# A change to a kernel

A Trainium2 kernel in raw Bass. Each change is traced through the code before it is run; then its result is given, and at the end why.

## The inputs

From the reference program:

~~~python
kernel_name = 'mk_seq_postln_d2_jaxref_r8_f1b0a7'
~~~

The reference program's inputs, by name, type and shape:

~~~text
L0_attn_x: float32 [8, 512, 128]
L0_attn_ln_w: float32 [128]
L0_attn_ln_b: float32 [128]
L0_attn_Wq: float32 [128, 64]
L0_attn_Wk: float32 [128, 64]
L0_attn_Wv: float32 [128, 128]
L0_attn_gk_w1: float32 [128, 16]
L0_attn_gk_w2: float32 [16, 64]
L0_attn_gk_b2: float32 [64]
L0_attn_Wg: float32 [128, 128]
L0_attn_rms_w: float32 [8]
L0_attn_Wo: float32 [128, 128]
L0_attn_W1: float32 [128, 256]
L0_attn_b1: float32 [256]
L0_attn_W2: float32 [256, 128]
L0_attn_b2: float32 [128]
L0_ffn_router_w: float32 [8, 128]
L0_ffn_experts_bias: float32 [8]
L0_ffn_w1: float32 [8, 128, 256]
L0_ffn_w3: float32 [8, 128, 256]
L0_ffn_w2: float32 [8, 256, 128]
L0_ffn_sw1: float32 [1, 128, 256]
L0_ffn_sw3: float32 [1, 128, 256]
L0_ffn_sw2: float32 [1, 256, 128]
L1_attn_w_qkv: float32 [384, 128]
L1_attn_w_fc: float32 [128, 128]
L1_attn_b_fc: float32 [128]
L1_attn_gamma: float32 [128]
L1_attn_beta: float32 [128]
L1_ffn_w1: float32 [128, 512]
L1_ffn_b1: float32 [512]
L1_ffn_w2: float32 [512, 128]
L1_ffn_b2: float32 [128]
~~~

## The kernel

This version passes the check below. Parts that the changes do not touch are left out, as marked.

~~~python
from contextlib import ExitStack
import concourse.bass as bass
from concourse import mybir
F32 = mybir.dt.float32
F32R = mybir.dt.float32r
I32 = mybir.dt.int32
U32 = mybir.dt.uint32
ALU = mybir.AluOpType
ACT = mybir.ActivationFunctionType
AX = mybir.AxisListType
P = 128
HEAD = 4
EPS = 1e-5
GATE_NORM = 16.0
def at(n):
    return HEAD + (max(n, 0) if isinstance(n, int) else n)
def build(nc, a, out):
    B, T, D = a["L0_attn_x"].shape
    assert D == P and B % 2 == 0
    TILES = T // P
# ... lines 21 to 24 left out
    E, _, HID = a["L0_ffn_w1"].shape
    HALVES = HID // P
    UNITS = (E + 1) * HALVES
# ... lines 28 to 31 left out
    with ExitStack() as ctx:
        def sb(name, shape, dt=F32):
            return ctx.enter_context(nc.sbuf_tensor(name, shape, dt))
        starts = {"pe": [], "act": [], "dve": [], "pool": []}
        def sem(name, engine=None):
            s = ctx.enter_context(nc.semaphore(name))
            if engine:
                starts[engine].append(s)
            return s
        apart = ctx.enter_context(nc.semaphore("apart"))
        def wait_apart(eng, s, value):
            eng.wait_ge(s, value)
            eng.sem_inc(apart, 1)
# ... lines 45 to 57 left out
        def there(b):
            return not isinstance(b, int) or 0 <= b < B
        bank = [ctx.enter_context(nc.psum_tensor(f"bank{i}", [P, 512], F32)) for i in range(8)]
        ident = sb("ident", [P, P])
        ones = sb("ones", [P, P])
        head_mean = sb("head_mean", [P, P])
        eps_row = sb("eps_row", [P, TILES])
        minus_half = sb("minus_half", [P, TILES])
# ... lines 66 to 72 stand in the diff
        gk_b = sb("gk_b", [HK, 1])
        b1_col = sb("b1_col", [P, MLP0])
        b2_col = sb("b2_col", [P, 1])
        ebias = sb("ebias", [P, E])
        f_b1 = sb("f_b1", [P, MLP1])
        f_b2 = sb("f_b2", [P, 1])
        bfc = sb("bfc", [P, P])
        gamma = sb("gamma", [P, P])
# ... lines 81 to 91 left out
        r_raw = sb("r_raw", [E, P])
        r_hi = sb("r_hi", [P, E], F32R)
        r_lo = sb("r_lo", [P, E], F32R)
# ... lines 95 to 100 left out
        R = sb("R", [P, B, TILES, P])
        gate = sb("gate", [P, B, T])
        rms_o = R[:, :, :, :].rearrange("p b j d -> p b (j d)")
        work = sb("work", [P, 24, T])
        workr = sb("workr", [P, 16, T], F32R)
        def buf(i):
            return work[:, i, :]
        def tok(i):
            return work[:, i, :].rearrange("p (j d) -> p j d", d=P)
        def bufr(i):
            return workr[:, i, :]
        wq_raw, wk_raw, wo_raw = buf(8)[:, 0:HK], buf(8)[:, HK:2 * HK], buf(9)[:, 0:P]
        gkw1, gkw1_t, gkw2 = buf(10)[:, 0:LOWR], work[0:LOWR, 11, 0:P], work[0:LOWR, 11, P:P + HK]
        w_raw = work[:, 12:16, :].rearrange("p n t -> p (n t)")[:, 0:NB0 * P].rearrange("p (n c) -> p n c", c=P)
        w_fold = work[:, 16:20, :].rearrange("p n t -> p (n t)")[:, 0:NB0 * P].rearrange("p (n c) -> p n c", c=P)
        EXPERTS = (E + 1) * HID
        UP1, DN1 = 3 * EXPERTS, 3 * EXPERTS + MLP1 * P
# ... lines 118 to 135 left out
        prep_dve = sem("prep_dve", "dve")
# ... lines 137 to 187 left out
        def flat(t):
            return t[:, :, :].rearrange("p a b -> p (a b)")
        def project(pe, o, start_col, x_hi, x_lo, start=True, stop=True):
            hi, lo = late(start_col)
            return mm3(pe, o, hi, lo, x_hi, x_lo, start=start, stop=stop)
        def mm3(pe, o, weight_hi, weight_lo, x_hi, x_lo, start=True, stop=True):
            pe.matmul(o, weight_hi, x_hi, start=start, stop=False)
            pe.matmul(o, weight_hi, x_lo, start=False, stop=False)
            return pe.matmul(o, weight_lo, x_hi, start=False, stop=stop)
        def turn_tiles(pe, o, x):
            for j in range(TILES):
                m = pe.transpose(o[:, j * P:(j + 1) * P], x(j), ident[:, :])
            return m
        class Norm:
            def __init__(self, name):
# ... lines 203 to 208 left out
                self.ready = sem(f"{name}_ready", "dve")
        def norm_moments(dve, n, b, x):
            for j in range(TILES):
                dve.bn_stats(n.stats[:, j, :], x[:, j, :]).then_inc(n.moments_ready, 1)
            wait_apart(dve, n.moments_ready, at((TILES + 1) * b + TILES))
            for j in range(TILES):
                i = dve.bn_aggr(n.moments[:, j, :], n.stats[:, j, :])
            i.then_inc(n.moments_ready, 1)
        def norm_rstd(pool, n, b):
            pool.wait_ge(n.moments_ready, at((TILES + 1) * (b + 1)))
            pool.tensor_tensor(n.var_eps[:, :], n.moments[:, :, 1], eps_row[:, :], ALU.add).then_inc(n.rstd_ready, 1)
            pool.wait_ge(n.rstd_ready, at(2 * b + 1))
            pool.tensor_tensor(n.rstd[:, :], n.var_eps[:, :], minus_half[:, :], ALU.pow).then_inc(n.rstd_ready, 1)
        def norm_apply(dve, n, b, o, x):
            dve.wait_ge(n.rstd_ready, at(2 * b + 2))
            for j in range(TILES):
                i = dve.tensor_scalar(o[:, j, :], x[:, j, :], n.moments[:, j, 0:1], n.rstd[:, j:j + 1],
                                      ALU.subtract, ALU.mult)
            i.then_inc(n.ready, 1)
# ... lines 228 to 277 left out
        def gla_loads(sp, load):
            with sp.Fori(1, B // 2) as i:
                b = 2 * i
                for r in range(2):
                    sp.wait_ge(g_norm.ready, at(b + r - 1))
                    load(b + r, r)
        def gla_pe(pe):
            def step(s, r):
# ... lines 286 to 302 left out
                if there(s):
                    pe.wait_ge(g_norm.ready, at(s + 1))
                    pe.wait_ge(g_ln_ready, at(s - 1))
                    turn_tiles(pe, bank[0], lambda j: g_xhat[r][:, j, :]).then_inc(g_turned, 1)
# ... lines 307 to 366 left out
        def gla_dve(dve):
            def step(s, r):
# ... lines 369 to 372 left out
                if there(b):
                    dve.wait_ge(g_v_ready, at(b + 1))
                    for k in range(DK):
                        dve.wait_ge(g_k_done, at(DK * b + k + 1))
                        dve.scalar_tensor_tensor(out=g_kv[k][:, :], in0=bank[4 + k][:, :], scalar=w_bias[:, K0 + k:K0 + k + 1],
                                                 in1=g_v[:, :], op0=ALU.add, op1=ALU.mult).then_inc(g_kv_ready, 1)
# ... lines 379 to 381 left out
                if there(b):
# ... lines 383 to 385 left out
                    dve.scalar_tensor_tensor(out=g_ls[:, :], in0=g_z[:, :], scalar=0.0, in1=g_log[:, :],
                                             op0=ALU.min, op1=ALU.subtract).then_inc(g_ls_ready, 1)
# ... lines 388 to 395 left out
                if there(b):
                    for k in range(DK):
# ... lines 398 to 404 left out
                        dve.scalar_tensor_tensor(out=g_S[k][:, :], in0=bank[Q_BANK[k]][:, :],
                                                 scalar=w_bias[:, Q0 + k:Q0 + k + 1], in1=g_S[k][:, :],
                                                 op0=ALU.add, op1=ALU.mult).then_inc(g_qS_ready, 1)
            pipelined(dve, step, 2)
        def gla_pool(pool):
            def step(s, r):
# ... lines 411 to 418 left out
                if there(s - 2):
                    pool.wait_ge(g_r_ready, at(s - 1))
                    pool.tensor_tensor(rms_o[:, s - 2, :], g_o[r][:, :], g_r[:, :], ALU.mult).then_inc(g_rms_ready, 1)
                if there(b):
# ... lines 423 to 428 left out
                    pool.tensor_tensor(g_o[1 - r][:, :], g_S[0][:, :], g_S[2][:, :], ALU.add).then_inc(g_o_ready, 1)
                if there(s):
                    for half, raw in enumerate((gate[:, s, :], rms_o[:, s, :])):
                        pool.wait_ge(late_hi, at(2 * s + half + 1))
                        pool.tensor_tensor(w_late_lo[:, half * B + s, :], raw, w_late_hi[:, half * B + s, :].bitcast(F32),
                                           ALU.subtract).then_inc(late_lo, 1)
# ... lines 435 to 467 left out
        h_out = Norm("h_out")
        def mid_sync(sp):
            def load(b, r):
                sp.dma_start(h_x[r][:, :, :], a["L0_attn_x"][b].rearrange("(j p) d -> p j d", p=P)).then_inc(h_loaded[r], 16)
            for r in range(2):
                sp.wait_ge(g_norm.ready, at(B - 1 + r))
# ... lines 474 to 479 left out
        def mid_pe(pe):
            def step(s, r):
# ... lines 482 to 489 left out
                if there(b):
                    pe.wait_ge(h_norm.ready, at(b + 1))
                    pe.wait_ge(h_lo_ready, at(b))
                    turn_tiles(pe, bank[2], lambda j: h_xhat[:, j, :]).then_inc(h_turned, 1)
# ... lines 494 to 502 left out
                if there(b):
                    pe.wait_ge(h_y_ready, at(b + 1))
                    pe.wait_ge(h_x1_ready, at(b))
                    turn_tiles(pe, bank[1], lambda j: h_y[:, j * P:(j + 1) * P]).then_inc(h_y_turned, 1)
# ... lines 507 to 514 left out
                if there(b):
                    pe.wait_ge(h_y2_ready, at(b + 1))
                    pe.wait_ge(h_acc_ready, at(b))
                    turn_tiles(pe, bank[6], lambda j: h_y2[:, j * P:(j + 1) * P]).then_inc(h_y2_turned, 1)
            pipelined(pe, step, 3)
        def mid_act(act):
            def step(s, r):
# ... lines 522 to 525 left out
                if there(b):
                    act.wait_ge(h_wo_done, at(b + 1))
                    act.wait_ge(h_y_turned, at(b))
                    act.activation(h_y[:, :], bank[0][:, :], ACT.Copy).then_inc(h_y_ready, 1)
                b = s - 2
                if there(b):
                    act.wait_ge(h_turned, at(b + 1))
                    act.wait_ge(h_up_done, at(MLP0 * b))
                    act.activation(h_hi[:, :], bank[2][:, :], ACT.Copy).then_inc(h_hi_ready, 1)
# ... lines 535 to 539 left out
                if there(s):
                    act.wait_ge(h_og_ready, at(s + 1))
                    act.wait_ge(h_wo_done, at(s - 1))
                    act.activation(h_oghi[r][:, :], h_og[:, :], ACT.Copy).then_inc(h_oghi_ready, 1)
# ... lines 544 to 551 left out
        def mid_dve(dve):
            def step(s, r):
                b = s - 1
                if there(b):
# ... lines 556 to 558 left out
                    dve.tensor_tensor(flat(h_x1), bank[1][:, :], flat(h_x[1 - r]), ALU.add).then_inc(h_x1_ready, 1)
# ... lines 560 to 562 left out
                if there(b):
                    dve.wait_ge(h_hi_ready, at(b + 1))
                    dve.wait_ge(h_up_done, at(MLP0 * b))
                    dve.tensor_tensor(h_lo[:, :], bank[2][:, :], h_hi[:, :].bitcast(F32), ALU.subtract).then_inc(h_lo_ready, 1)
                if there(s):
                    dve.wait_ge(h_tanh_ready, at(s + 1))
                    dve.scalar_tensor_tensor(out=h_gs[:, :], in0=h_tanh[:, :], scalar=1.0, in1=gate[:, s, :],
                                             op0=ALU.add, op1=ALU.mult).then_inc(h_gs_ready, 1)
# ... lines 571 to 573 left out
                    dve.tensor_tensor(h_og[:, :], h_gs[:, :], rms_o[:, s, :], ALU.mult).then_inc(h_og_ready, 1)
                b = s - 1
                if there(b):
                    dve.wait_ge(h_turned, at(b))
                    norm_apply(dve, h_norm, b, h_xhat, h_x1)
                b = s - 3
                if there(b):
                    dve.wait_ge(h_y2_turned, at(b + 1))
                    dve.wait_ge(h_xx_ready, at(b + 1))
                    dve.wait_ge(h_out.ready, at(b))
                    dve.tensor_tensor(flat(h_acc), bank[6][:, :], R[:, b, :, :].rearrange("p a b -> p (a b)"),
                                      ALU.add).then_inc(h_acc_ready, 1)
                    dve.wait_ge(h_acc_ready, at(b + 1))
                    norm_moments(dve, h_out, b, h_acc)
# ... lines 588 to 594 left out
                if there(b):
                    norm_apply(dve, h_out, b, R[:, b, :, :], h_acc)
            pipelined(dve, step, 3)
        def mid_pool(pool):
            def step(s, r):
                b = s - 1
                if there(b):
                    norm_rstd(pool, h_norm, b)
                    pool.wait_ge(h_x1_ready, at(b + 1))
                    pool.tensor_tensor(R[:, b, :, :].rearrange("p a b -> p (a b)"), flat(h_x[1 - r]), flat(h_x1), ALU.add)\
                        .then_inc(h_xx_ready, 1)
                if there(s):
                    pool.wait_ge(h_oghi_ready, at(s + 1))
                    pool.wait_ge(h_wo_done, at(s - 1))
                    pool.tensor_tensor(h_oglo[r][:, :], h_og[:, :], h_oghi[r][:, :].bitcast(F32), ALU.subtract)\
                        .then_inc(h_oglo_ready, 1)
                b = s - 3
                if there(b):
                    norm_rstd(pool, h_out, b)
                b = s - 2
                if there(b):
                    for c in range(MLP0):
                        pool.wait_ge(h_uphi_ready, at(MLP0 * b + c + 1))
                        pool.wait_ge(h_down_done, at(b - 1))
                        pool.tensor_tensor(h_uplo[c][r][:, :], h_up[c][:, :], h_uphi[c][r][:, :].bitcast(F32), ALU.subtract)\
                            .then_inc(h_uplo_ready, 1)
            pipelined(pool, step, 3)
        DOWN_LAG = 3
        RING = 4
        assert (2 * UNITS) % RING == 0
        m_x = [tok(0), tok(1)]
        m_hi, m_lo = [bufr(0), bufr(1)], [bufr(2), bufr(3)]
        m_logit = sb("m_logit", [P, TILES, E])
        m_top = sb("m_top", [P, TILES, 8])
        m_top_i = sb("m_top_i", [P, TILES, 8], U32)
        m_top_f = sb("m_top_f", [P, TILES, 2])
        m_diff = sb("m_diff", [P, TILES])
        m_th = sb("m_th", [P, TILES])
# ... lines 633 to 642 stand in the diff
        m_loaded = [sem(f"m_loaded{i}") for i in range(2)]
        m_turned = sem("m_turned", "pe")
        m_hi_ready = sem("m_hi_ready", "act")
        m_lo_ready = sem("m_lo_ready", "dve")
        m_logit_done = sem("m_logit_done", "pe")
        m_logit_ready = sem("m_logit_ready", "dve")
        m_chain = sem("m_chain", "dve")
# ... lines 650 to 655 stand in the diff
        m_silu_ready = sem("m_silu_ready", "act")
        m_sc_ready = sem("m_sc_ready", "dve")
        m_prod_ready = sem("m_prod_ready", "dve")
        m_phi_ready = sem("m_phi_ready", "act")
        m_plo_ready = sem("m_plo_ready", "pool")
        m_down_done = sem("m_down_done", "pe")
        m_y_ready = sem("m_y_ready", "act")
        m_y_turned = sem("m_y_turned", "pe")
        m_acc_ready = sem("m_acc_ready", "dve")
        m_out = Norm("m_out")
        ROUTED = E * HALVES
        CHAIN = 8
        def moe_sync(sp):
            for r in range(2):
                sp.wait_ge(h_out.ready, at(r + 1))
                sp.wait_ge(h_xx_ready, at(B - 1 + r))
                sp.dma_start(m_x[r][:, :, :], R[:, r, :, :]).then_inc(m_loaded[r], 16)
# ... lines 673 to 680 stand in the diff
        def moe_pe(pe):
            pe.wait_ge(h_out.ready, at(B))
# ... lines 683 to 702 stand in the diff
                slots, before = units(s, r), units(s - 1, 1 - r)
                for u in range(UNITS):
                    if there(b):
                        if u == 0:
                            pe.wait_ge(m_lo_ready, at(b + 1))
                        up(b, u, q)
                        if u >= HALVES and u % HALVES == 0:
                            if u == HALVES:
                                pe.wait_ge(m_cwlo_ready, at(b + 1))
                            weight(b, u // HALVES - 1, q)
# ... lines 713 to 765 stand in the diff
                if there(b):
                    phi(b, UNITS - 1, slots[UNITS - 1])
            pipelined(act, step, 2)
# ... lines 769 to 837 stand in the diff
                b = s - 1
# ... lines 839 to 847 stand in the diff
            pipelined(pool, step, 2)
        c_x = [tok(0), tok(1)]
        c_hi, c_lo = [bufr(0), bufr(1)], [bufr(2), bufr(3)]
        c_qhi, c_qlo = [bufr(4), bufr(5)], [bufr(6), bufr(7)]
        c_xsum = buf(13)[:, 0:P]
        c_z = [buf(14 + i)[:, 0:P] for i in range(2)]
        c_xb = tok(2)
        c_max, c_bias, c_den, c_rden, c_att = [sb(f"c_{n}", [P, TILES]) for n in ("max", "bias", "den", "rden", "att")]
        c_exp = [buf(3 + j) for j in range(TILES)]
# ... lines 857 to 882 left out
        def att_sync(sp):
            for r in range(2):
                sp.wait_ge(m_out.ready, at(B - 1 + r))
                sp.dma_start(c_x[r][:, :, :], R[:, r, :, :]).then_inc(c_loaded[r], 16)
            with sp.Fori(1, B // 2) as i:
                b = 2 * i
                for r in range(2):
                    sp.wait_ge(c_xbeta_ready, at(b + r - 1))
                    sp.wait_ge(c_xsum_done, at(b + r - 1))
                    sp.dma_start(c_x[r][:, :, :], R[:, b + r, :, :]).then_inc(c_loaded[r], 16)
        def att_pe(pe):
            pe.wait_ge(m_out.ready, at(B))
            def step(s, r):
                if there(s):
                    pe.wait_ge(c_loaded[r], 8 * (s - r) + 16)
                    pe.wait_ge(c_lo_ready, at(s))
                    turn_tiles(pe, bank[0], lambda j: c_x[r][:, j, :]).then_inc(c_turned, 1)
# ... lines 900 to 904 left out
                for j in range(TILES):
# ... lines 906 to 912 left out
                    if j == 1 and there(s):
                        pe.wait_ge(c_lo_ready, at(s + 1))
                        pe.wait_ge(c_qlo_ready, at(s))
                        mm3(pe, bank[1][:, :], qk_hi[:, :], qk_lo[:, :], c_hi[r][:, :], c_lo[r][:, :]).then_inc(c_q_done, 1)
# ... lines 917 to 920 left out
        def att_act(act):
            def step(s, r):
                if there(s):
                    act.wait_ge(c_turned, at(s + 1))
                    act.wait_ge(c_score_done, at(TILES * (s - 1)))
                    act.activation(c_hi[r][:, :], bank[0][:, :], ACT.Copy).then_inc(c_hi_ready, 1)
                    act.wait_ge(c_xsum_done, at(s + 1))
                    act.wait_ge(c_z_done, at(s))
                    act.activation(c_xsum[:, :], bank[2][:, 0:P], ACT.Copy).then_inc(c_xsum_ready, 1)
                b = s - 1
                for j in range(TILES):
                    if there(b):
                        act.wait_ge(c_bias_ready, at(TILES * b + j + 1))
                        act.wait_ge(c_att_ready, at(b))
                        act.activation(c_exp[j][:, :], bank[4 + j][:, :], ACT.Exp, bias=c_bias[:, j:j + 1], scale=SCALE,
                                       accum_out=c_den[:, j:j + 1]).then_inc(c_exp_ready, 1)
                    if j == 1 and there(s):
                        act.wait_ge(c_q_done, at(s + 1))
                        act.activation(c_qhi[r][:, :], bank[1][:, :], ACT.Copy).then_inc(c_qhi_ready, 1)
                        act.wait_ge(c_z_done, at(s + 1))
                        act.wait_ge(c_h_ready, at(s - 1))
                        act.activation(c_z[r][:, :], bank[3][:, 0:P], ACT.Copy).then_inc(c_z_ready, 1)
            pipelined(act, step, 2)
        def att_dve(dve):
            def step(s, r):
# ... lines 946 to 965 left out
                if there(s - 2):
                    dve.wait_ge(c_hg_ready, at(s - 1))
                    dve.wait_ge(c_xbeta_ready, at(s - 1))
                    dve.wait_ge(c_out.ready, at(s - 2))
                    dve.tensor_tensor(flat(c_acc), flat(c_hg), flat(c_xbeta[r]), ALU.add).then_inc(c_acc_ready, 1)
                    dve.wait_ge(c_acc_ready, at(s - 1))
                    norm_moments(dve, c_out, s - 2, c_acc)
                if there(b):
# ... lines 974 to 976 left out
                    dve.tensor_tensor(c_att[:, :], c_den[:, :], c_rden[:, :], ALU.mult).then_inc(c_att_ready, 1)
# ... lines 978 to 980 left out
                    dve.wait_ge(c_inner.ready, at(b))
# ... lines 982 to 990 left out
        def att_pool(pool):
            def row(x):
                return x[:, :].unsqueeze(1).broadcast_to([P, TILES, P])
            def step(s, r):
                b = s - 1
                if there(s - 2):
                    pool.wait_ge(c_inner.ready, at(s - 1))
                    pool.wait_ge(c_acc_ready, at(s - 2))
                    pool.tensor_tensor(c_hg[:, :, :], c_hhat[:, :, :], row(gamma), ALU.mult).then_inc(c_hg_ready, 1)
                if there(s):
                    pool.wait_ge(c_loaded[r], 8 * (s - r) + 16)
                    pool.wait_ge(c_h_ready, at(s))
                    pool.tensor_tensor(c_xb[:, :, :], c_x[r][:, :, :], row(bfc), ALU.add).then_inc(c_xb_ready, 1)
                    pool.wait_ge(c_acc_ready, at(s - 1))
                    pool.tensor_tensor(c_xbeta[r][:, :, :], c_x[r][:, :, :], row(beta), ALU.add).then_inc(c_xbeta_ready, 1)
                if there(s - 2):
                    norm_rstd(pool, c_out, s - 2)
                if there(b):
                    norm_rstd(pool, c_inner, b)
# ... lines 1010 to 1031 left out
        def mlp_sync(sp):
            def load(b, r):
                wait_apart(sp, c_out.ready, at(b + 1))
                sp.dma_start(f_x[r][:, :, :], R[:, b, :, :]).then_inc(f_loaded[r], 16)
            def store(b, r):
                wait_apart(sp, f_out.ready, at(b + 1))
# ... lines 1038 to 1052 left out
        def mlp_pe(pe):
            pe.wait_ge(c_out.ready, at(B))
            def step(s, r):
                if there(s):
                    pe.wait_ge(f_loaded[r], 8 * (s - r) + 16)
                    pe.wait_ge(f_lo_ready, at(s))
                    turn_tiles(pe, bank[0], lambda j: f_x[r][:, j, :]).then_inc(f_turned, 1)
# ... lines 1060 to 1074 left out
                if there(b):
                    pe.wait_ge(f_y_ready, at(b + 1))
                    pe.wait_ge(f_acc_ready, at(b))
                    turn_tiles(pe, bank[2], lambda j: f_y[:, j * P:(j + 1) * P]).then_inc(f_y_turned, 1)
            pipelined(pe, step, 2)
        def mlp_act(act):
            def step(s, r):
                if there(s):
                    act.wait_ge(f_turned, at(s + 1))
                    act.wait_ge(f_up_done, at(MLP1 * s))
                    act.activation(f_hi[:, :], bank[0][:, :], ACT.Copy).then_inc(f_hi_ready, 1)
                b = s - 1
                if there(b):
                    act.wait_ge(f_down_done, at(b + 1))
                    act.wait_ge(f_y_turned, at(b))
                    act.activation(f_y[:, :], bank[1][:, :], ACT.Identity, bias=f_b2[:, :]).then_inc(f_y_ready, 1)
                if there(s):
                    for c in range(MLP1):
                        act.wait_ge(f_up_done, at(MLP1 * s + c + 1))
                        act.wait_ge(f_uplo_ready, at(MLP1 * s + c - 1))
                        act.activation(f_up[c % 2][:, :], bank[4 + c][:, :], ACT.Gelu, bias=f_b1[:, c:c + 1])\
                           .then_inc(f_gelu_ready, 1)
            pipelined(act, step, 2)
        def mlp_dve(dve):
            def step(s, r):
                if there(s):
                    dve.wait_ge(f_hi_ready, at(s + 1))
                    dve.wait_ge(f_up_done, at(MLP1 * s))
                    dve.tensor_tensor(f_lo[:, :], bank[0][:, :], f_hi[:, :].bitcast(F32), ALU.subtract).then_inc(f_lo_ready, 1)
                    for c in range(MLP1):
                        dve.wait_ge(f_gelu_ready, at(MLP1 * s + c + 1))
                        dve.wait_ge(f_down_done, at(s - 1))
                        dve.tensor_copy(f_uphi[c][r][:, :], f_up[c % 2][:, :]).then_inc(f_uphi_ready, 1)
                b, q = s - 1, 1 - r
                if there(b):
                    dve.wait_ge(f_y_turned, at(b + 1))
                    dve.wait_ge(f_out.ready, at(b))
                    dve.tensor_tensor(flat(f_acc), bank[2][:, :], flat(f_x[q]), ALU.add).then_inc(f_acc_ready, 1)
                    dve.wait_ge(f_acc_ready, at(b + 1))
                    norm_moments(dve, f_out, b, f_acc)
                    if not isinstance(b, int) or b >= 2:
                        dve.wait_ge(f_stored[q], 8 * (b - q))
                    norm_apply(dve, f_out, b, f_res[q], f_acc)
            pipelined(dve, step, 3)
        def mlp_pool(pool):
            def step(s, r):
                if there(s):
                    for c in range(MLP1):
                        pool.wait_ge(f_uphi_ready, at(MLP1 * s + c + 1))
                        pool.wait_ge(f_down_done, at(s - 1))
                        pool.tensor_tensor(f_uplo[c][r][:, :], f_up[c % 2][:, :], f_uphi[c][r][:, :].bitcast(F32), ALU.subtract)\
                            .then_inc(f_uplo_ready, 1)
                if there(s - 1):
                    norm_rstd(pool, f_out, s - 1)
# ... lines 1129 to 1143 left out
            moe_sync(sp)
            att_sync(sp)
            mlp_sync(sp)
        @block.gpsimd
        def _(pool):
            open_semaphores(pool, "pool")
            pool.memset(ident[:, :], 0.0).then_inc(pool_chain, 1)
# ... lines 1151 to 1156 stand in the diff
            pool.affine_select(out=ident[:, :], in_=ident[:, :], compare_op=ALU.not_equal, fill=1.0, base=0,
                               pattern=[[-1, P]], channel_multiplier=1).then_inc(pool_chain, 1)
            hm = head_mean[:, :].rearrange("p (h v) -> p h v", v=DV)
            pool.affine_select(out=hm, in_=hm, compare_op=ALU.is_ge, fill=0.0, base=0,
                               pattern=[[-DV, H], [0, DV]], channel_multiplier=1).then_inc(pool_chain, 1)
            pool.wait_ge(pool_chain, at(8))
            pool.affine_select(out=hm, in_=hm, compare_op=ALU.is_ge, fill=0.0, base=DV - 1,
                               pattern=[[DV, H], [0, DV]], channel_multiplier=-1).then_inc(pool_chain, 1)
            pool.tensor_copy(iota_e[:, :], iota_i[:, :]).then_inc(const_made, 1)
# ... lines 1166 to 1169 left out
            pool.wait_ge(h_out.ready, at(B))
            moe_pool(pool)
            pool.wait_ge(m_out.ready, at(B))
            att_pool(pool)
            pool.wait_ge(c_out.ready, at(B))
            mlp_pool(pool)
        @block.vector
        def _(dve):
            open_semaphores(dve, "dve")
            dve.wait_ge(early, 16 * len(EARLY))
            def by_key(w, k):
                return w.rearrange("d (h k) -> d k h", k=DK)[:, k, :].unsqueeze(2)
            for k in range(DK):
                dve.tensor_scalar(w_raw[:, Q0 + k, :].rearrange("d (h v) -> d h v", v=DV),
                                  by_key(wq_raw[:, :], k).broadcast_to([P, H, DV]), float(DK) ** -0.5, None, ALU.mult)
                dve.tensor_copy(w_raw[:, K0 + k, :].rearrange("d (h v) -> d h v", v=DV),
                                by_key(wk_raw[:, :], k).broadcast_to([P, H, DV]))
            dve.tensor_scalar(wo_scaled[:, :], wo_raw[:, :], rms_col[:, :], 0.5, ALU.mult, ALU.mult).then_inc(prep_dve, 1)
            dve.wait_ge(pool_chain, at(9))
# ... lines 1189 to 1195 stand in the diff
            for i in range(P // HK):
# ... lines 1197 to 1202 stand in the diff
            dve.tensor_copy(flat(w_hi), flat(w_fold)).then_inc(prep_dve, 1)
            dve.wait_ge(prep_dve, at(6))
            dve.tensor_tensor(wo_lo[:, :], wo_scaled[:, :], wo_hi[:, :].bitcast(F32), ALU.subtract)
            dve.tensor_tensor(flat(w_lo), flat(w_fold), flat(w_hi).bitcast(F32), ALU.subtract).then_inc(prep_dve, 1)
            dve.wait_ge(prep_pe, at(3))
            dve.tensor_copy(w_bias[:, V:UP0], bank[2][:, V:UP0])
            dve.tensor_tensor(w_bias[0:HK, GK:GK + 1], bank[2][0:HK, GK:GK + 1], gk_b[:, :], ALU.add)
            dve.tensor_tensor(w_bias[:, UP0:NB0], bank[2][:, UP0:NB0], b1_col[:, :], ALU.add).then_inc(prep_dve, 1)
# ... lines 1211 to 1214 left out
            dve.tensor_copy(r_hi[:, :], bank[3][:, 0:E]).then_inc(prep_dve, 1)
            dve.wait_ge(prep_dve, at(9))
            dve.tensor_tensor(r_lo[:, :], bank[3][:, 0:E], r_hi[:, :].bitcast(F32), ALU.subtract)
            dve.tensor_copy(qk_hi[:, :], bank[4][:, 0:P]).then_inc(prep_dve, 1)
            dve.wait_ge(prep_dve, at(10))
            dve.tensor_tensor(qk_lo[:, :], bank[4][:, 0:P], qk_hi[:, :].bitcast(F32), ALU.subtract)
            dve.tensor_copy(fc_t[:, :], bank[5][:, 0:P]).then_inc(prep_dve, 1)
            dve.wait_ge(prep_pe, at(5))
            dve.tensor_copy(vfc[:, :], bank[6][:, 0:P]).then_inc(prep_dve, 1)
# ... lines 1224 to 1228 left out
        def _(act):
            open_semaphores(act, "act")
            act.preload_act_table_set("natural_log_exp_and_others")
            act.wait_ge(prep_dve, at(8))
# ... lines 1233 to 1239 left out
            act.wait_ge(h_out.ready, at(B))
            moe_act(act)
            act.preload_act_table_set("exp_and_others")
            act.wait_ge(m_out.ready, at(B))
            att_act(act)
            act.preload_act_table_set("gelu_and_others")
            act.wait_ge(c_out.ready, at(B))
            mlp_act(act)
        @block.tensor
        def _(pe):
# ... lines 1250 to 1252 left out
            pe.transpose(bank[0][0:LOWR, 0:P], gkw1[:, :], ident[:, :]).then_inc(prep_pe, 1)
            pe.wait_ge(prep_dve, at(3))
            pe.matmul(bank[1][:, 0:HK], gkw1_t[:, :], gkw2[:, :], start=True, stop=True).then_inc(prep_pe, 1)
            pe.wait_ge(prep_dve, at(4))
# ... lines 1257 to 1259 left out
            pe.wait_ge(prep_dve, at(8))
# ... lines 1261 to 1265 left out
            pe.transpose(bank[5][:, 0:P], fc_raw[:, :], ident[:, :]).then_inc(prep_pe, 1)
            pe.wait_ge(prep_dve, at(11))
            pe.matmul(bank[6][:, 0:P], qkv_raw[:, 2, :], fc_t[:, :], start=True, stop=True).then_inc(prep_pe, 1)
            pe.wait_ge(prep_dve, at(12))
# ... lines 1270 to 1294 left out
~~~

## The check

Each version is built for the chip and then run in the instruction-level simulator with its race detector on. The run must end, and the outputs must be finite and agree with the reference within bounds. A version can fail by a data race, a semaphore race, a deadlock, NaN or inf, wrong values, a read of memory that it has not written, or a refusal by the build. The simulator fills memory that was never written with NaN and refuses most reads of bytes that still belong to an earlier tile.

## Change 1, to the kernel above

~~~diff
--- before.py
+++ after.py
@@ -66,7 +66,9 @@
         iota_i = sb("iota_i", [P, E], I32)
         iota_e = sb("iota_e", [P, E])
         spread_k = sb("spread_k", [HK, DK, P], F32R)
-        pick_e = sb("pick_e", [E, E, P], F32R)
+        LO_ROW = 32
+        pick_raw = sb("pick_raw", [LO_ROW + E, E])
+        pick_e = sb("pick_e", [LO_ROW + E, E, P], F32R)
         ln_w = sb("ln_w", [P, 1])
         ln_b = sb("ln_b", [P, 1])
         rms_col = sb("rms_col", [P, 1])
@@ -633,10 +635,10 @@
         m_w = sb("m_w", [P, 2, TILES])
         m_one = [sb(f"m_one{i}", [P, TILES, E]) for i in range(2)]
         m_part = [sb(f"m_part{i}", [P, TILES, E]) for i in range(2)]
-        m_cw = sb("m_cw", [P, TILES, E])
-        m_cwhi, m_cwlo = [[workr[0:E, i, :] for i in pair] for pair in ((4, 5), (6, 7))]
-        m_silu, m_prod = [buf(2), buf(3)], [buf(4), buf(5)]
-        m_sc, m_y = buf(6), buf(7)
+        m_cw = sb("m_cw", [P, TILES, LO_ROW + E])
+        m_parts = [workr[0:LO_ROW + E, i, :] for i in (4, 5)]
+        m_silu, m_sc, m_prod = [buf(2), buf(3)], [buf(9), buf(10)], [buf(4), buf(5), buf(11), buf(12)]
+        m_y = buf(7)
         m_phi = [bufr(8 + i) for i in range(RING)]
         m_plo = [bufr(12 + i) for i in range(RING)]
         m_acc = tok(8)
@@ -650,6 +652,7 @@
         m_th_ready = sem("m_th_ready", "act")
         m_cw_turned = sem("m_cw_turned", "pe")
         m_cwhi_ready = sem("m_cwhi_ready", "dve")
+        m_gate_done = sem("m_gate_done", "pe")
         m_cwlo_ready = sem("m_cwlo_ready", "dve")
         m_up_done = sem("m_up_done", "pe")
         m_cw_done = sem("m_cw_done", "pe")
@@ -673,8 +676,7 @@
             with sp.Fori(1, B // 2) as i:
                 b = 2 * i
                 for r in range(2):
-                    wait_apart(sp, m_acc_ready, at(b + r - 1))
-                    wait_apart(sp, h_out.ready, at(b + r + 1))
+                    wait_apart(sp, m_turned, at(b + r - 1))
                     sp.dma_start(m_x[r][:, :, :], R[:, b + r, :, :]).then_inc(m_loaded[r], 16)
         def units(s, r):
             return [((1 - r) * UNITS + u) % RING for u in range(UNITS)]
@@ -683,20 +685,19 @@
             def up(b, u, q):
                 e, c = divmod(u, HALVES)
                 pe.wait_ge(m_prod_ready, at(UNITS * b + u - 1))
-                project(pe, bank[2 + u % 2][:, :], e * HID + c * P, m_hi[q], m_lo[q])
+                project(pe, bank[2 + u % 2][:, :], e * HID + c * P, m_hi[q], m_lo[q]).then_inc(m_gate_done, 1)
                 project(pe, bank[4 + u % 2][:, :], EXPERTS + e * HID + c * P, m_hi[q], m_lo[q])\
                     .then_inc(m_up_done, 1)
             def weight(b, e, q):
                 pe.wait_ge(m_sc_ready, at(ROUTED * b + HALVES * e))
-                pe.matmul(bank[1][:, :], pick_e[:, e, :], m_cwhi[q][:, :], start=True, stop=False)
-                pe.matmul(bank[1][:, :], pick_e[:, e, :], m_cwlo[q][:, :], start=False, stop=True).then_inc(m_cw_done, 1)
-            def down(b, u, slot):
+                pe.matmul(bank[1][:, :], pick_e[:, e, :], m_parts[q][:, :], start=True, stop=True).then_inc(m_cw_done, 1)
+            def down(b, u, slot, q):
                 e, c = divmod(u, HALVES)
                 pe.wait_ge(m_phi_ready, at(UNITS * b + u + 1))
                 pe.wait_ge(m_plo_ready, at(UNITS * b + u + 1))
                 if u == 0:
-                    pe.wait_ge(m_y_ready, at(b))
-                project(pe, bank[6][:, :], 2 * EXPERTS + e * HID + c * P, m_phi[slot], m_plo[slot],
+                    pe.wait_ge(m_y_ready, at(b - 1))
+                project(pe, bank[6 + q][:, :], 2 * EXPERTS + e * HID + c * P, m_phi[slot], m_plo[slot],
                         start=u == 0, stop=u == UNITS - 1).then_inc(m_down_done, 1)
             def step(s, r):
                 b, q = s - 1, 1 - r
@@ -713,53 +714,53 @@
                     v = u - DOWN_LAG
                     if v < 0:
                         if there(s - 2):
-                            down(s - 2, UNITS + v, before[v])
+                            down(s - 2, UNITS + v, before[v], r)
                     elif there(b):
-                        down(b, v, slots[v])
-                    if u == 5 and there(s - 2):
-                        pe.wait_ge(m_y_ready, at(s - 1))
-                        pe.wait_ge(m_logit_ready, at(s - 1))
-                        turn_tiles(pe, bank[7], lambda j: m_y[:, j * P:(j + 1) * P]).then_inc(m_y_turned, 1)
-                    if u == 7 and there(s):
+                        down(b, v, slots[v], q)
+                    if u == 1 and there(s):
                         pe.wait_ge(m_loaded[r], 8 * (s - r) + 16)
                         pe.wait_ge(m_cwlo_ready, at(s))
                         turn_tiles(pe, bank[0], lambda j: m_x[r][:, j, :]).then_inc(m_turned, 1)
-                    if u == 10 and there(s):
+                    if u == 4 and there(s - 2):
+                        pe.wait_ge(m_y_ready, at(s - 1))
+                        pe.wait_ge(m_lo_ready, at(s + 1) if there(s) else at(s))
+                        turn_tiles(pe, bank[0], lambda j: m_y[:, j * P:(j + 1) * P]).then_inc(m_y_turned, 1)
+                    if u == 7 and there(s):
                         pe.wait_ge(m_lo_ready, at(s + 1))
                         pe.wait_ge(m_acc_ready, at(s - 1))
                         for j in range(TILES):
-                            m = mm3(pe, bank[7][:, j * E:(j + 1) * E], m_hi[r][:, j * P:(j + 1) * P],
+                            m = mm3(pe, bank[0][:, j * E:(j + 1) * E], m_hi[r][:, j * P:(j + 1) * P],
                                     m_lo[r][:, j * P:(j + 1) * P], r_hi[:, :], r_lo[:, :])
                         m.then_inc(m_logit_done, 1)
                     if u == 15 and there(s):
                         pe.wait_ge(m_chain, at(CHAIN * s + CHAIN))
                         for j in range(TILES):
-                            m = pe.transpose(bank[0][0:E, j * P:(j + 1) * P], m_cw[:, j, :], ident[:, :])
+                            m = pe.transpose(bank[0][0:LO_ROW + E, j * P:(j + 1) * P], m_cw[:, j, :], ident[:, :])
                         m.then_inc(m_cw_turned, 1)
             pipelined(pe, step, 2)
         def moe_act(act):
             def phi(b, u, slot):
                 act.wait_ge(m_prod_ready, at(UNITS * b + u + 1))
                 act.wait_ge(m_down_done, at(UNITS * b + u + 1 - RING))
-                act.activation(m_phi[slot][:, :], m_prod[u % 2][:, :], ACT.Copy).then_inc(m_phi_ready, 1)
+                act.activation(m_phi[slot][:, :], m_prod[slot][:, :], ACT.Copy).then_inc(m_phi_ready, 1)
             def step(s, r):
                 b = s - 1
                 slots = units(s, r)
                 for u in range(UNITS):
                     if there(b):
-                        act.wait_ge(m_up_done, at(UNITS * b + u + 1))
+                        act.wait_ge(m_gate_done, at(UNITS * b + u + 1))
                         act.wait_ge(m_prod_ready, at(UNITS * b + u - 1))
                         act.activation(m_silu[u % 2][:, :], bank[2 + u % 2][:, :], ACT.Silu).then_inc(m_silu_ready, 1)
                         if u >= 1:
                             phi(b, u - 1, slots[u - 1])
+                    if u == 2 and there(s):
+                        act.wait_ge(m_turned, at(s + 1))
+                        act.wait_ge(m_up_done, at(UNITS * (s - 1)))
+                        act.activation(m_hi[r][:, :], bank[0][:, :], ACT.Copy).then_inc(m_hi_ready, 1)
                     if u == 3 and there(s - 2):
                         act.wait_ge(m_down_done, at(UNITS * (s - 1)))
                         act.wait_ge(m_y_turned, at(s - 2))
-                        act.activation(m_y[:, :], bank[6][:, :], ACT.Copy).then_inc(m_y_ready, 1)
-                    if u == 8 and there(s):
-                        act.wait_ge(m_turned, at(s + 1))
-                        act.wait_ge(m_up_done, at(UNITS * (s - 1)))
-                        act.activation(m_hi[r][:, :], bank[0][:, :], ACT.Copy).then_inc(m_hi_ready, 1)
+                        act.activation(m_y[:, :], bank[6 + r][:, :], ACT.Copy).then_inc(m_y_ready, 1)
                     if u == 12 and there(s):
                         act.wait_ge(m_chain, at(CHAIN * s + 2))
                         act.activation(m_th[:, :], m_diff[:, :], ACT.Tanh, scale=0.5).then_inc(m_th_ready, 1)
@@ -769,69 +770,89 @@
         def moe_dve(dve):
             def wide(x):
                 return x.unsqueeze(2).broadcast_to([P, TILES, E])
-            def step(s, r):
-                b = s - 1
-                def link(i, n):
+            def routing(s, r, u):
+                def so_far(n):
+                    wait_apart(dve, m_chain, at(CHAIN * s + n))
+                if u == 8:
+                    dve.wait_ge(m_logit_done, at(s + 1))
+                    dve.tensor_tensor(m_logit[:, :, :], bank[0][:, 0:TILES * E].rearrange("p (j e) -> p j e", e=E),
+                                      ebias[:, :].unsqueeze(1).broadcast_to([P, TILES, E]), ALU.add)\
+                       .then_inc(m_logit_ready, 1)
+                if u == 9:
+                    wait_apart(dve, m_logit_ready, at(s + 1))
+                    for j in range(TILES):
+                        i = dve.max(m_top[:, j, :], m_logit[:, j, :])
                     i.then_inc(m_chain, 1)
-                    wait_apart(dve, m_chain, at(CHAIN * s + n))
+                if u == 10:
+                    so_far(1)
+                    dve.tensor_tensor(m_diff[:, :], m_top[:, :, 0], m_top[:, :, 1], ALU.subtract).then_inc(m_chain, 1)
+                    for j in range(TILES):
+                        i = dve.max_index(m_top_i[:, j, :], m_top[:, j, :], m_logit[:, j, :])
+                    i.then_inc(m_chain, 1)
+                if u == 11:
+                    so_far(3)
+                    dve.tensor_copy(m_top_f[:, :, :], m_top_i[:, :, 0:2]).then_inc(m_chain, 1)
+                if u == 12:
+                    so_far(4)
+                    for n in range(2):
+                        i = dve.tensor_tensor(m_one[n][:, :, :], iota_e[:, :].unsqueeze(1).broadcast_to([P, TILES, E]),
+                                              wide(m_top_f[:, :, n]), ALU.is_equal)
+                    i.then_inc(m_chain, 1)
+                if u == 13:
+                    dve.wait_ge(m_th_ready, at(s + 1))
+                    dve.tensor_scalar(m_w[:, 0, :], m_th[:, :], 0.5, 0.5, ALU.mult, ALU.add)
+                    dve.tensor_scalar(m_w[:, 1, :], m_th[:, :], -0.5, 0.5, ALU.mult, ALU.add).then_inc(m_chain, 1)
+                    so_far(6)
+                    for n in range(2):
+                        i = dve.tensor_tensor(m_part[n][:, :, :], m_one[n][:, :, :], wide(m_w[:, n, :]), ALU.mult)
+                    i.then_inc(m_chain, 1)
+                if u == 14:
+                    so_far(7)
+                    for start in (0, LO_ROW):
+                        i = dve.tensor_tensor(m_cw[:, :, start:start + E], m_part[0][:, :, :], m_part[1][:, :, :], ALU.add)
+                    i.then_inc(m_chain, 1)
+                if u == 16:
+                    dve.wait_ge(m_cw_turned, at(s + 1))
+                    dve.wait_ge(m_cw_done, at(E * (s - 1)))
+                    dve.tensor_copy(m_parts[r][:, :], bank[0][0:LO_ROW + E, :]).then_inc(m_cwhi_ready, 1)
+                if u == 17:
+                    dve.wait_ge(m_cwhi_ready, at(s + 1))
+                    low = m_parts[r][LO_ROW:LO_ROW + E, :]
+                    dve.tensor_tensor(low, bank[0][LO_ROW:LO_ROW + E, :], low.bitcast(F32), ALU.subtract)\
+                       .then_inc(m_cwlo_ready, 1)
+            def step(s, r):
+                b = s - 1
+                slots = units(s, r)
                 for u in range(UNITS):
                     if there(b):
                         x = m_silu[u % 2][:, :]
                         dve.wait_ge(m_silu_ready, at(UNITS * b + u + 1))
                         if u >= HALVES:
                             dve.wait_ge(m_cw_done, at(E * b + (u - HALVES) // HALVES + 1))
-                            dve.wait_ge(m_prod_ready, at(UNITS * b + u))
-                            dve.tensor_tensor(m_sc[:, :], bank[1][:, :], x, ALU.mult).then_inc(m_sc_ready, 1)
+                            dve.wait_ge(m_prod_ready, at(UNITS * b + u - 1))
+                            dve.tensor_tensor(m_sc[u % 2][:, :], bank[1][:, :], x, ALU.mult).then_inc(m_sc_ready, 1)
                             dve.wait_ge(m_sc_ready, at(ROUTED * b + u - HALVES + 1))
-                            x = m_sc[:, :]
-                        dve.wait_ge(m_plo_ready, at(UNITS * b + u - 1))
-                        dve.wait_ge(m_phi_ready, at(UNITS * b + u - 1))
-                        dve.tensor_tensor(m_prod[u % 2][:, :], bank[4 + u % 2][:, :], x, ALU.mult).then_inc(m_prod_ready, 1)
-                    if u == 6 and there(s - 2):
-                        dve.wait_ge(m_y_turned, at(s - 1))
-                        dve.wait_ge(m_out.ready, at(s - 2))
-                        dve.tensor_tensor(flat(m_acc), bank[7][:, :], flat(m_x[r]), ALU.add).then_inc(m_acc_ready, 1)
-                        dve.wait_ge(m_acc_ready, at(s - 1))
-                        norm_moments(dve, m_out, s - 2, m_acc)
-                    if u == 8 and there(s - 2):
-                        norm_apply(dve, m_out, s - 2, R[:, s - 2, :, :], m_acc)
-                    if u == 9 and there(s):
+                            x = m_sc[u % 2][:, :]
+                        dve.wait_ge(m_up_done, at(UNITS * b + u + 1))
+                        dve.wait_ge(m_plo_ready, at(UNITS * b + u + 1 - RING))
+                        dve.wait_ge(m_phi_ready, at(UNITS * b + u + 1 - RING))
+                        dve.tensor_tensor(m_prod[slots[u]][:, :], bank[4 + u % 2][:, :], x, ALU.mult).then_inc(m_prod_ready, 1)
+                    if u == 2 and there(s):
                         dve.wait_ge(m_hi_ready, at(s + 1))
                         dve.tensor_tensor(m_lo[r][:, :], bank[0][:, :], m_hi[r][:, :].bitcast(F32), ALU.subtract)\
                            .then_inc(m_lo_ready, 1)
-                    if u == 11 and there(s):
-                        dve.wait_ge(m_logit_done, at(s + 1))
-                        dve.tensor_tensor(m_logit[:, :, :], bank[7][:, 0:TILES * E].rearrange("p (j e) -> p j e", e=E),
-                                          ebias[:, :].unsqueeze(1).broadcast_to([P, TILES, E]), ALU.add)\
-                           .then_inc(m_logit_ready, 1)
-                        wait_apart(dve, m_logit_ready, at(s + 1))
-                        for j in range(TILES):
-                            i = dve.max(m_top[:, j, :], m_logit[:, j, :])
-                        link(i, 1)
-                        link(dve.tensor_tensor(m_diff[:, :], m_top[:, :, 0], m_top[:, :, 1], ALU.subtract), 2)
-                        for j in range(TILES):
-                            i = dve.max_index(m_top_i[:, j, :], m_top[:, j, :], m_logit[:, j, :])
-                        link(i, 3)
-                        link(dve.tensor_copy(m_top_f[:, :, :], m_top_i[:, :, 0:2]), 4)
-                        for n in range(2):
-                            i = dve.tensor_tensor(m_one[n][:, :, :], iota_e[:, :].unsqueeze(1).broadcast_to([P, TILES, E]),
-                                                  wide(m_top_f[:, :, n]), ALU.is_equal)
-                        link(i, 5)
-                    if u == 13 and there(s):
-                        dve.wait_ge(m_th_ready, at(s + 1))
-                        dve.tensor_scalar(m_w[:, 0, :], m_th[:, :], 0.5, 0.5, ALU.mult, ALU.add)
-                        link(dve.tensor_scalar(m_w[:, 1, :], m_th[:, :], -0.5, 0.5, ALU.mult, ALU.add), 6)
-                        for n in range(2):
-                            i = dve.tensor_tensor(m_part[n][:, :, :], m_one[n][:, :, :], wide(m_w[:, n, :]), ALU.mult)
-                        link(i, 7)
-                        link(dve.tensor_tensor(m_cw[:, :, :], m_part[0][:, :, :], m_part[1][:, :, :], ALU.add), 8)
-                    if u == 16 and there(s):
-                        dve.wait_ge(m_cw_turned, at(s + 1))
-                        dve.wait_ge(m_cw_done, at(E * (s - 1)))
-                        dve.tensor_copy(m_cwhi[r][:, :], bank[0][0:E, :]).then_inc(m_cwhi_ready, 1)
-                        dve.wait_ge(m_cwhi_ready, at(s + 1))
-                        dve.tensor_tensor(m_cwlo[r][:, :], bank[0][0:E, :], m_cwhi[r][:, :].bitcast(F32), ALU.subtract)\
-                           .then_inc(m_cwlo_ready, 1)
+                    if u == 5 and there(s - 2):
+                        dve.wait_ge(m_y_turned, at(s - 1))
+                        dve.wait_ge(m_out.ready, at(s - 2))
+                        dve.tensor_tensor(flat(m_acc), bank[0][:, :], R[:, s - 2, :, :].rearrange("p a b -> p (a b)"),
+                                          ALU.add).then_inc(m_acc_ready, 1)
+                    if u == 6 and there(s - 2):
+                        dve.wait_ge(m_acc_ready, at(s - 1))
+                        norm_moments(dve, m_out, s - 2, m_acc)
+                    if u == 7 and there(s - 2):
+                        norm_apply(dve, m_out, s - 2, R[:, s - 2, :, :], m_acc)
+                    if there(s):
+                        routing(s, r, u)
             pipelined(dve, step, 2)
         def moe_pool(pool):
             def step(s, r):
@@ -839,9 +860,10 @@
                 slots = units(s, r)
                 for u in range(UNITS):
                     if there(b):
+                        slot = slots[u]
                         pool.wait_ge(m_phi_ready, at(UNITS * b + u + 1))
                         pool.wait_ge(m_down_done, at(UNITS * b + u + 1 - RING))
-                        pool.tensor_tensor(m_plo[slots[u]][:, :], m_prod[u % 2][:, :], m_phi[slots[u]][:, :].bitcast(F32),
+                        pool.tensor_tensor(m_plo[slot][:, :], m_prod[slot][:, :], m_phi[slot][:, :].bitcast(F32),
                                            ALU.subtract).then_inc(m_plo_ready, 1)
                     if u == 6 and there(s - 2):
                         norm_rstd(pool, m_out, s - 2)
@@ -1151,6 +1173,7 @@
             pool.memset(ones[:, :], 1.0).then_inc(pool_chain, 1)
             pool.memset(head_mean[:, :], 1.0 / DV).then_inc(pool_chain, 1)
             pool.memset(eps_row[:, :], EPS).then_inc(pool_chain, 1)
+            pool.memset(m_cw[:, :, :], 0.0)
             pool.memset(minus_half[:, :], -0.5).then_inc(pool_chain, 1)
             pool.iota(iota_i[:, :], pattern=[[1, E]], base=0, channel_multiplier=0).then_inc(pool_chain, 1)
             pool.wait_ge(pool_chain, at(6))
@@ -1189,7 +1212,8 @@
             for k in range(DK):
                 dve.tensor_copy(spread_k[:, k, :].rearrange("p (h v) -> p h v", v=DV),
                                 by_key(ident[0:HK, 0:HK], k).broadcast_to([HK, H, DV]))
-            dve.tensor_copy(pick_e[:, :, :], ident[0:E, 0:E].unsqueeze(2).broadcast_to([E, E, P])).then_inc(prep_dve, 1)
+            dve.tensor_tensor(pick_raw[:, :], ident[0:LO_ROW + E, 0:E], ident[0:LO_ROW + E, LO_ROW:LO_ROW + E], ALU.add)\
+               .then_inc(prep_dve, 1)
             dve.wait_ge(prep_pe, at(1))
             dve.tensor_copy(gkw1_t[:, :], bank[0][0:LOWR, 0:P]).then_inc(prep_dve, 1)
             dve.wait_ge(prep_pe, at(2))
@@ -1197,6 +1221,7 @@
                 g = dve.tensor_copy(w_raw[:, GK, i * HK:(i + 1) * HK], bank[1][:, 0:HK])
             g.then_inc(prep_dve, 1)
             dve.wait_ge(prep_dve, at(4))
+            dve.tensor_copy(pick_e[:, :, :], pick_raw[:, :].unsqueeze(2).broadcast_to([LO_ROW + E, E, P]))
             dve.tensor_scalar(flat(w_fold), flat(w_raw), ln_w[:, :], None, ALU.mult).then_inc(prep_dve, 1)
             dve.wait_ge(prep_dve, at(5))
             dve.tensor_copy(wo_hi[:, :], wo_scaled[:, :])
~~~

### Trace

1. The diff, hunk by hunk.
- Constants: `LO_ROW = 32`, new `pick_raw` [40, E], `pick_e` grows from E to LO_ROW + E partitions.
- Buffers: `m_cw` widens to LO_ROW + E columns; `m_parts` (workr 4, 5) replaces `m_cwhi`/`m_cwlo`; `m_sc` becomes bufs 9, 10; `m_prod` becomes bufs 4, 5, 11, 12.
- Semaphore `m_gate_done` added on PE.
- `moe_sync`: the waits on `m_acc_ready` and `h_out.ready` become one on `m_turned`.
- `moe_pe`: gate increment; one weight matmul; `down` alternates banks 6 and 7; x turn at u 1, y turn at u 4, logits at u 7, cw turn at u 15, the last four all in bank 0.
- `moe_act`: silu waits `m_gate_done`; hi at u 2; y reads `bank[6 + r]`.
- `moe_dve`: `routing` spread over u 8 to 17; new waits; accumulation reads `R`.
- `moe_pool`: `m_prod[slot]`.
- Setup: memset of `m_cw`; `pick_raw` built; the `pick_e` copy moved.

2. Sizes. `dve.max` fills 8 columns and the units reach u = 17. The shapes E = 8, HALVES = 2, UNITS = 18, TILES = 4 fit the printed lines and are used as trial numbers; the finding in step 9 does not depend on them. Growth in SBUF is about half a KiB, so no sum is made.

3. Is `pick_e` right and written in time? `pick_raw` adds `ident[0:40, 0:8]` and `ident[0:40, 32:40]`, so rows e and 32 + e hold a one in column e and rows 8 to 31 hold zeros. Both inputs start at partition 0, after `dve.wait_ge(pool_chain, at(9))`. It takes over increment 2 of `prep_dve`, and the copy into `pick_e` follows the wait for 4. The later counts are unchanged. Increment 5, on `w_fold`, covers `pick_e`. Closed.

4. Are columns 8 to 31 of `m_cw` defined? `pool.memset(m_cw[:, :, :], 0.0)` has no increment of its own, but each Pool core takes its instructions in order. The later `pool_chain` increments need every core to finish, and DVE waits for the ninth. At u 14 DVE writes columns 0:8 and 32:40. The transpose gives 40 rows, and u 16 copies all of them into `m_parts[r]`. At u 17 rows 32 to 39 become bank value minus high part, over the very bytes read, after `m_cwhi_ready`. The operands `pick_e[:, e, :]` and `m_parts[q]` both start at partition 0 with 40 rows. No undefined byte enters the matmul, which sums hi and lo.

5. Does `m_chain` still count 8? u 9 gives 1; u 10 gives 2 (`m_diff`) and 3; u 11 gives 4; u 12 gives 5; u 13 gives 6 and 7; u 14 gives 8. ACT's tanh waits for `CHAIN * s + 2`, which is `m_diff`. Each reader calls `so_far` with the count of its producer. Closed.

6. The removed SP waits. Load of sample 2 into `m_x[0]` waits `m_turned` at(1), so PE has read sample 0. DVE no longer reads `m_x`, because the accumulation takes `R[:, s - 2]`, still unnormalised until u 7. `R[:, 2]` comes from the earlier phase; PE passed `h_out.ready` at(B) before any `m_turned`, so the order carries over to SP. Closed.

7. Unit buffers. Prod u writes `m_prod[slots[u]]` after phi and plo of u − 4. `m_sc[u % 2]` is rewritten after `m_prod_ready` reaches u − 1, meaning prods 0 to u − 2 are done. Silu needs only the gate, and DVE now waits `m_up_done` before reading `bank[4 + u % 2]`. `up` rewrites banks 2 and 4 after prod u − 2. Down of b uses bank 6 + b % 2 and waits `m_y_ready` at(b − 1), so sample b − 2 has left that bank; ACT reads `bank[6 + r]` for s − 2, the same parity. Closed.

8. Bank 0 in a middle trip, s = 2. The x turn waits `m_cwlo_ready` at(2), so sample 1's parts have been read. ACT and DVE copy hi and lo at u 2. At u 4 the y turn waits `m_lo_ready` at(3), which this step's lo brings. DVE adds at u 5; logits wait `m_acc_ready` at(1); the cw transpose waits for chain 24, past the logits read. No cycle appears: y needs downs 15 to 17 of sample 0, issued at u 0 to 2. At s = 0 and 1 the y turn is skipped by `there(s - 2)`.

9. The last trips. Which `s` values run the y turn? `there(s - 2)` must hold for sample B − 1, whose remaining downs, `down(s - 2, UNITS + v, ...)`, and y evacuation are written under s − 2 alone. So s = B + 1 must run; the body of `pipelined` is left out, but no other step can finish the last sample.
The added wait is `pe.wait_ge(m_lo_ready, at(s + 1) if there(s) else at(s))`.
- s = B − 1: at(B), that is HEAD + B.
- s = B: `there(B)` is false, so at(B), HEAD + B.
- s = B + 1: `there(B + 1)` is false, so at(B + 1), HEAD + B + 1.

What increments `m_lo_ready`? Only the DVE line under `if u == 2 and there(s)`, one increment per s from 0 to B − 1. The scale is fixed by the wait at s = 0, at(1), after one increment. The final value is HEAD + B. The wait at s = B + 1 asks for one more than will ever arrive.

10. Could another increment supply it? The name `m_lo_ready` occurs in waits on PE and in that single `then_inc`. The opening of the semaphores must give HEAD; anything one higher would let `up` at b = 0 pass before its lo exists. The neighbouring wait, `m_y_ready` at(s − 1), gives at(B) at s = B + 1, which is reached; the new line has the clamp right for s = B only.

11. What follows on the engines. PE stops before turning y of sample B − 1. DVE stops at u 5 on `m_y_turned` at(B), so `m_acc_ready` and `m_out.ready` stay one short. Pool stops in `norm_rstd`, and ACT and SP stop at `m_out.ready` in the attention phase.

12. Could another failure come sooner? At s = B no x turn guards bank 0 before the y turn, so does DVE still read sample B − 1's parts there? `weight` at u = 2 waits `m_cwlo_ready` at(b + 1) = at(B), before u 4, which orders it. At s = B + 1 the accumulation read of step B lies before DVE's later prods at s = B, which PE's final downs wait for through phi and plo. Neither is a race.

13. Ranking. One certain fault remains, met on every schedule: PE's wait on `m_lo_ready` at s = B + 1 exceeds all its increments by one. The operand shapes, the zeroed `m_cw` columns and the sharing of bank 0 hold up. The expected outcome is a kernel that hangs in the drain of the expert phase, whether the build or the simulator reports it.

Verdict before the run: it deadlocks (chance of passing: 3 in 100).

### Result

The version deadlocked.

~~~text
DeadlockException: Deadlock detected!
simulate(): machine quiescent with 15 timeline(s) still parked — deadlock:
  The program has branches, so an instruction said to be still to come may never run.
  Core 0: PE is stuck at I-7278 (Matmult, kernel.py:201): m_lo_ready (Sem178) is 12 and must be >= 13. Everything found on this core that adds to it has run; DVE I-2853 (TensorTensor, kernel.py:842) is the last in program order.
  Core 0: ACT is stuck at I-5146 (EventSemaphore, just before kernel.py:948): m_out_ready (Sem200) is 11 and must be >= 12. DVE I-3357 (TensorScalarPtr, kernel.py:227) would add 1, but comes 14 instructions after I-3340, where DVE is stuck.
  Core 0: PL is stuck at I-1078 (TensorTensor, kernel.py:221): m_out_moments_ready (Sem198) is 39 and must be >= 44. DVE I-3343 (BNStats, kernel.py:214) would add 1, but comes 2 instructions after I-3340, wh
~~~

## Trying a fix

Step 9 found this fault: PE's y turn at s = B + 1 asks `m_lo_ready` for at(B + 1). With HEAD = 4, the message's 12 and 13 give B = 8. The else branch must ask for at(B), the final count, in both drain steps. No other printed wait has the slip.

~~~diff
--- before.py
+++ after.py
@@ -724,5 +724,5 @@
                     if u == 4 and there(s - 2):
                         pe.wait_ge(m_y_ready, at(s - 1))
-                        pe.wait_ge(m_lo_ready, at(s + 1) if there(s) else at(s))
+                        pe.wait_ge(m_lo_ready, at(s + 1 if there(s) else B))
                         turn_tiles(pe, bank[0], lambda j: m_y[:, j * P:(j + 1) * P]).then_inc(m_y_turned, 1)
                     if u == 7 and there(s):
~~~

Steps with `there(s)` keep their wait, s = B keeps at(B), and s = B + 1 now gets at(B), which DVE has reached. Bank 0 stays ordered in the last turn: the final downs wait through `m_phi_ready` on products that DVE issues after its previous read of the bank. No space or semaphore count changes. The remaining risk is a fault in the last expert step or in the attention and MLP phases, which the hang kept from finishing; nothing printed points to one. Chance of passing: 90 in 100.

The patched version passed the check.

The run confirms that the expert phase drains and the later phases end with correct outputs; the patched version was not run on a chip. The patch cures the fault. `at(s + 1 if there(s) else B)` changes the value only at s = B + 1, so no overlap and no part of the change is given up. The code shows no other place that needs mending.

## Why change 1 failed

The deciding rule comes from the code and the message: a wait may not exceed the opening value plus all the increments of its semaphore. Before the change the y turn waited for `m_logit_ready` at(s − 1), which is at(B) at s = B + 1 and is reached. A chip would hang too, since nothing else in the printed code raises `m_lo_ready`; no chip run is shown.

The trace in hindsight. Step 9 decided it, and step 11's chain through DVE, Pool and ACT agrees with the message.

Step 5 is false in "Each reader calls `so_far`": ACT's tanh uses `act.wait_ge(m_chain, ...)` and PE's transposes use `pe.wait_ge(m_chain, ...)`. Its counts hold.

Step 9 inferred the range of s, since the body of `pipelined` is left out; the message settles that s = 9 ran. Step 10's opening value is settled too: ACT's wait for 12 is at(B), so B = 8, and `m_lo_ready` at 12 after its 8 increments began at 4. Step 2's TILES = 4 fits the moments counts: 39 = 4 + 5·7 and 44 = 4 + 5·8. Its E and HALVES follow from the printed shape of `L0_ffn_w1`. The patched version's pass bears out step 13, which left one certain fault.

To carry over. When a wait in a pipelined step moves to another semaphore, evaluate it at every drain step and compare it with the last value its increments can reach. Where each sample adds one, a wait that the drain steps reach may ask for no more than the number of samples above the opening value.
